# A change to a kernel

A Trainium2 kernel in raw Bass. Each change is traced through the code before it is run; then its result is given, and at the end why.

## The inputs

From the reference program:

~~~python
kernel_name = 'mk_perceiver_d2_seqx_r8_123c5b'
~~~

The reference program's inputs, by name, type and shape:

~~~text
x: float32 [64, 64, 128]
ctx_768: float32 [64, 128, 96]
mask_BxS2_bk0: bool [64, 128]
L0_xattn_ln_x_g: float32 [96]
L0_xattn_ln_x_b: float32 [96]
L0_xattn_ln_l_g: float32 [128]
L0_xattn_ln_l_b: float32 [128]
L0_xattn_qn_g: float32 [64]
L0_xattn_kn_g: float32 [64]
L0_xattn_Wq: float32 [128, 128]
L0_xattn_Wkv: float32 [256, 96]
L0_xattn_Wlkv: float32 [256, 128]
L0_xattn_Wo: float32 [128, 128]
L0_xattn_bo: float32 [128]
L0_attn_W_qkv: float32 [384, 128]
L0_ffn_ln_g: float32 [128]
L0_ffn_ln_b: float32 [128]
L0_ffn_bn_g: float32 [128]
L0_ffn_bn_b: float32 [128]
L0_ffn_bn_mean: float32 [128]
L0_ffn_bn_var: float32 [128]
L0_ffn_Wr: float32 [128, 8]
L0_ffn_br: float32 [8]
L0_ffn_W_down: float32 [8, 128, 64]
L0_ffn_b_down: float32 [8, 64]
L0_ffn_W_up: float32 [8, 64, 128]
L0_ffn_b_up: float32 [8, 128]
L1_xattn_Wq: float32 [128, 128]
L1_xattn_bq: float32 [128]
L1_xattn_Wk: float32 [96, 128]
L1_xattn_bk: float32 [128]
L1_xattn_Wv: float32 [96, 128]
L1_xattn_bv: float32 [128]
L1_xattn_Wo: float32 [128, 128]
L1_xattn_bo: float32 [128]
L1_attn_global_token: float32 [1, 1, 128]
L1_attn_qkv_w: float32 [384, 128]
L1_attn_proj_w: float32 [128, 128]
L1_attn_proj_b: float32 [128]
L1_ffn_router_w: float32 [8, 128]
L1_ffn_gate_w: float32 [8, 128, 256]
L1_ffn_gate_b: float32 [8, 256]
L1_ffn_up_w: float32 [8, 128, 256]
L1_ffn_up_b: float32 [8, 256]
L1_ffn_down_w: float32 [8, 256, 128]
L1_ffn_down_b: float32 [8, 128]
~~~

## The kernel

This version passes the check below. Parts that the changes do not touch are left out, as marked.

~~~python
from contextlib import ExitStack
import concourse.bass as bass
from concourse import mybir
ALU = mybir.AluOpType
ACT = mybir.ActivationFunctionType
F32 = mybir.dt.float32
BF16 = mybir.dt.bfloat16
U8 = mybir.dt.uint8
AX_X = mybir.AxisListType.X
P = 128
B, S, C = 64, 64, 128
TILES = B * S // P
M, CC = 128, 96
G = 4
GW = G * P
GROUPS = TILES // G
EPS = 1e-5
RMS_EPS = 1e-8
NEG = -1e30
HD0 = 64
NK0 = M + S
HP, HD = 8, 8
SC0 = HD0 ** -0.5
SC1 = C ** -0.5
SC4 = 16 ** -0.5
SC5 = HD ** -0.5
E = 8
H0 = 64
CH0 = E * H0 // P
FC = 2
PAIR_TURNS = TILES // 2
GROUP_TURNS = GROUPS // 2
LNX_G, LNX_B, LNL_G, LNL_B, QN_G, KN_G, FLN_G, FLN_B, BN_G, BN_B, BN_M, BN_V, BQ4, BK4, GTOK = range(15)
BDOWN = 15
GATE_B = BDOWN + CH0
UP_B = GATE_B + E * FC
BV4H = UP_B + E * FC
NCOLS = BV4H + 2
BO0, BO4, BO5 = range(3)
def perceiver_kernel(nc, x, ctx, ctxT, mask, cols, rows, br, iota8, ident, headmask, sel2, qneg, e64, esel,
                     w_kv0, w_qkv0, w_o0, w_qkv1, w_r2, w_down2, w_up2, b_up2,
                     w_q4, w_k4, w_v4, w_o4, w_qkv5, w_o5, w_r6, w_gate6, w_up6, w_down6, b_down6, out):
    with ExitStack() as stack:
        def sb(name, shape, dt=F32):
            return stack.enter_context(nc.sbuf_tensor(name, shape, dt))
        def sem(name):
            return stack.enter_context(nc.semaphore(name))
        def two(name):
            return [sem(f"{name}_{s}") for s in range(2)]
        bank = [[stack.enter_context(nc.psum_tensor(f"bank{s}{i}", [P, 512], F32)) for i in range(2)] for s in range(2)]
        wide = [stack.enter_context(nc.psum_tensor(f"wide{s}", [P, 2, 512], F32)) for s in range(2)]
        x_sb = sb("x_sb", [P, TILES * C])
        ctx_sb = sb("ctx_sb", [P, B * CC])
# ... lines 54 to 56 left out
        mean = sb("mean", [P, TILES])
        rstd = sb("rstd", [P, TILES])
        cmean = sb("cmean", [P, B])
        crstd = sb("crstd", [P, B])
        st_a = sb("st_a", [P, B])
        st_b = sb("st_b", [P, B])
        st_c = sb("st_c", [P, B])
        st_d = sb("st_d", [P, B])
        st_v = sb("st_v", [P, B])
        neg_half = sb("neg_half", [P, B])
        cols_sb = sb("cols_sb", [P, NCOLS])
        rows_sb = sb("rows_sb", [P, 3, C])
        br_sb = sb("br_sb", [B, E])
        iota_sb = sb("iota_sb", [P, E])
        id_sb = sb("id_sb", [P, P])
        hm_sb = sb("hm_sb", [P, 2 * HP])
        sel2_sb = sb("sel2_sb", [2, P], BF16)
        qneg_sb = sb("qneg_sb", [1, P], BF16)
        e64_sb = sb("e64_sb", [1, 4 * (S + 1)], BF16)
        esel_sb = sb("esel_sb", [E, E * H0])
        mask_sb = sb("mask_sb", [2, TILES * M], U8)
        mneg = sb("mneg", [2, TILES * M], BF16)
        wkv0 = sb("wkv0", [CC, 2 * C])
        wqkv0 = sb("wqkv0", [P, 3 * C])
        wo0 = sb("wo0", [P, C])
        wqkv1 = sb("wqkv1", [P, 3 * C])
        wr2 = sb("wr2", [P, E])
        wdown2 = sb("wdown2", [P, E * H0])
        wup2 = sb("wup2", [P, CH0, C])
# ... lines 86 to 97 left out
        gq0 = sb("gq0", [P, 1])
        bq4s = sb("bq4s", [P, 1])
        def col(i):
            return cols_sb[:, i:i + 1]
        def pairs(name, shape, dt=F32):
            return [sb(f"{name}{s}", shape, dt) for s in range(2)]
# ... lines 104 to 112 left out
        loaded = sem("loaded")
        consts = sem("consts")
        vec = sem("vec")
        stat_var = sem("stat_var")
        stat_rstd = sem("stat_rstd")
        x_done = sem("x_done")
        block = stack.enter_context(nc.Block())
        loads = [(x_sb[:, :].rearrange("p (t c) -> p t c", c=C), x), (ctx_sb[:, :].rearrange("p (b c) -> p b c", c=CC), ctx),
                 (cols_sb[:, :], cols), (rows_sb[:, :, :], rows), (br_sb[:, :], br), (iota_sb[:, :], iota8),
                 (id_sb[:, :], ident), (hm_sb[:, :], headmask), (sel2_sb[:, :], sel2), (qneg_sb[:, :], qneg),
                 (e64_sb[:, :], e64), (esel_sb[:, :], esel), (mask_sb[:, :], mask), (wkv0[:, :], w_kv0),
                 (wqkv0[:, :], w_qkv0), (wo0[:, :], w_o0)]
        later = [(wqkv1[:, :], w_qkv1), (wr2[:, :], w_r2), (wdown2[:, :], w_down2), (wup2[:, :, :], w_up2),
                 (bup2[:, :], b_up2), (wq4[:, :], w_q4), (wk4[:, :], w_k4), (wv4[:, :], w_v4), (wo4[:, :, :], w_o4),
                 (wqkv5[:, :], w_qkv5), (wo5[:, :, :], w_o5), (wr6[:, :], w_r6), (wgate6[:, :, :], w_gate6),
                 (wup6[:, :, :], w_up6), (wdown6[:, :, :], w_down6), (bdown6[:, :], b_down6)]
        LOADED = 16 * len(loads)
        loaded_later = sem("loaded_later")
        LATER = 16 * len(later)
# ... lines 132 to 176 left out
        xg = pairs("xg", [P, 2, S + 1])
# ... lines 178 to 209 left out
        d_ones, d_gtok, d_bq = sem("d_ones"), sem("d_gtok"), sem("d_bq")
# ... lines 211 to 216 left out
        st = stats[:, :].rearrange("p (t k) -> p t k", k=6)
        cst = cstats[:, :].rearrange("p (t k) -> p t k", k=6)
        KX = S + 1
        def xt(tile, n=1):
            return x_sb[:, bass.ds(tile * C, n * C)]
        def spread(ap, n):
            return ap.unsqueeze(len(ap.shape)).to_broadcast(list(ap.shape) + [n])
        def live(c):
            return 0 <= c < B
        def live_tile(i):
            return 0 <= i < TILES
        def run_tiles(eng, slot):
            for c in range(-1, 5):
                slot(0, c)
            with eng.Fori(0, 6) as t:
                for c in range(5, 9):
                    slot(t, c)
            for c in range(29, TILES + 5):
                slot(0, c)
        def run_slots(eng, k, slot):
            first = k * (B // 4)
            for c in range(-3, 6):
                slot(first, c)
            with eng.Fori(first, first + 13) as t:
                for c in range(6, 10):
                    slot(t, c)
            for c in range(6 + 13 * 4, B + 6):
                slot(first, c)
        @block.sync
        def _(sp):
            for dst, src in loads:
                sp.dma_start(dst, src).then_inc(loaded, 16)
            for dst, src in later:
                sp.dma_start(dst, src).then_inc(loaded_later, 16)
            for s in range(2):
                sp.dma_start(ctxT_s[s][:, :], ctxT[:, s * 2 * M:(s + 1) * 2 * M]).then_inc(d_ctx[s], 16)
            with sp.Fori(1, PAIR_TURNS) as t:
                for s in range(2):
                    sp.wait_ge(d_vp, 2 * t + s - 1)
                    sp.dma_start(ctxT_s[s][:, :], ctxT[:, bass.ds((2 * t + s) * 2 * M, 2 * M)]).then_inc(d_ctx[s], 16)
            with sp.Fori(0, GROUPS) as g:
                sp.wait_ge(f_upd, g + 1)
                sp.dma_start(out[:, bass.ds(g * G, G), :],
                             xt(g * G, G).rearrange("p (t c) -> p t c", c=C)).then_inc(stored, 16)
            sp.wait_ge(stored, 16 * GROUPS)
        @block.gpsimd
        def _(pool):
            nc.gpsimd.memset(neg_half[:, :], -0.5).then_inc(consts, 1)
            pool.wait_ge(consts, 1)
            def power(n, dst, width):
                pool.wait_ge(stat_var, n)
                nc.gpsimd.tensor_tensor(dst, st_v[:, 0:width], neg_half[:, 0:width], ALU.pow).then_inc(stat_rstd, 1)
            pool.wait_ge(loaded_later, LATER)
            power(1, rstd[:, :], TILES)
            power(2, crstd[:, :], B)
            def pool_tile_slot(t, c):
                u = 4 * t + c
                if live_tile(c):
                    pool.wait_ge(a_normed, u + 1)
                    nc.gpsimd.tensor_tensor(xt(u), xt(u), rows_sb[:, BO0, :], ALU.add).then_inc(a_xb, 1)
                    pool.wait_ge(a_raw, u + 1)
                    nc.gpsimd.tensor_tensor(sq[c % 2][:, 0:256], qkl[c % 4][:, 0:256], qkl[c % 4][:, 0:256], ALU.mult)
                    pool.wait_ge(a_vals, u + 1)
                    nc.gpsimd.tensor_tensor(sq[c % 2][:, 256:512].rearrange("p (b k) -> p b k", b=2),
                                            kvc[c % 4][:, :, 0:P], kvc[c % 4][:, :, 0:P], ALU.mult).then_inc(a_sq, 1)
                    pool.wait_ge(a_ssm, u + 1)
                    nc.gpsimd.tensor_tensor(sm[c % 2][:, 16:24], sm[c % 2][:, 8:16], neg_half[:, 0:8],
                                            ALU.pow).then_inc(a_rk, 1)
            run_tiles(pool, pool_tile_slot)
            power(3, rstd[:, :], TILES)
            for s in range(2):
                nc.gpsimd.memset(pbd[s], 0.0).then_inc(b_zero, 1)
            power(4, rstd[:, :], TILES)
            pool.wait_ge(c_route, 1)
            nc.gpsimd.tensor_tensor(rt[:, 1:2], rt[:, 0:1], neg_half[:, 0:1], ALU.pow).then_inc(c_exp, 1)
            pool.wait_ge(c_spread_s, 1)
            with pool.Fori(0, GROUP_TURNS) as t:
                for s in range(2):
                    g = 2 * t + s
                    pool.wait_ge(c_h, 2 * CH0 * t + s + 1)
                    nc.gpsimd.tensor_copy(ctok[s].rearrange("p (b q) -> p b q", q=S),
                                          spread(coefT[:, bass.ds(g * 2 * G, 2 * G)], S)).then_inc(c_tok, 1)
            for k, bo, n in ((0, BO4, 5), (1, BO5, 6)):
                power(n, rstd[:, :], TILES)
                if k == 0:
                    for s in range(2):
                        nc.gpsimd.memset(vaug[s][:, :, :, 16:17], 1.0).then_inc(d_ones, 1)
                        nc.gpsimd.memset(on4[s][:, HP * HD:P], 0.0).then_inc(d_ones, 1)
                def pool_slot(t, c):
                    u, b, here = 4 * t + c, c % 2, 2 * t + c // 2
                    par = (c // 2 + 1) % 2
# ... lines 308 to 312 left out
                    if live_tile(c // 2 + 1):
# ... lines 314 to 316 left out
                        nc.gpsimd.tensor_tensor(
                            big[par][:, b, :, :],
                            xT[par][:, 256 + b * S:256 + (b + 1) * S].unsqueeze(1).to_broadcast([P, 2 * HP, S]),
                            spread(hm_sb[:, :], S), ALU.mult).then_inc(d_qm, 1)
                    if b == 1 and live_tile(c // 2 + 2):
                        pool.wait_ge(d_normed, here + 3)
                        tile = here + 2 - k * TILES
                        nc.gpsimd.tensor_tensor(xt(tile), xt(tile), rows_sb[:, bo, :], ALU.add).then_inc(d_xb, 1)
                run_slots(pool, k, pool_slot)
            power(7, rstd[:, :], TILES)
        @block.scalar
        def _(act):
            ID, EXP = ACT.Identity, ACT.Exp
            act.wait_ge(loaded, LOADED)
            act.wait_ge(loaded_later, LATER)
            act.wait_ge(vec, 2)
            def act_tile_slot(t, c):
                u, s = 4 * t + c, c % 2
                if live_tile(c):
                    act.wait_ge(a_turned, u + 1)
                    nc.scalar.activation(lnT[s], T1_ps[:, 0:P], ID, bias=col(LNL_B), scale=col(LNL_G))
                    nc.scalar.activation(cnT[s][0:CC, :], T1_ps[0:CC, P:3 * P], ID, bias=cols_sb[0:CC, LNX_B:LNX_B + 1],
                                         scale=cols_sb[0:CC, LNX_G:LNX_G + 1]).then_inc(a_lnT, 1)
                if live_tile(c - 4):
                    act.wait_ge(a_pT, u - 3)
                    nc.scalar.activation(pT0[s][:, 0:2 * P], T3_ps[:, 0:2 * P], ID)
                    nc.scalar.activation(pT0[s][0:S, 2 * P:4 * P], T3_ps[0:S, 2 * P:4 * P], ID).then_inc(a_pTs, 1)
                if live_tile(c - 3):
                    act.wait_ge(a_nmx, u - 2)
                    q = (c - 3) % 2
                    for h in range(2):
                        ins = nc.scalar.activation(p0[q][:, h, :], S0_ps[:, h, 0:NK0], EXP,
                                                   bias=sm[q][:, 24 + h:25 + h], scale=1.0,
                                                   accum_out=sm[q][:, 26 + h:27 + h])
                    ins.then_inc(a_exp, 1)
                if live_tile(c - 2):
                    act.wait_ge(a_qkT, u - 1)
                    nc.scalar.activation(qT0[s], T2_ps[:, 0:P], ID, scale=gq0[:, 0:1])
                    nc.scalar.activation(kT0[s], T2_ps[:, P:4 * P], ID).then_inc(a_qTs, 1)
                if live_tile(c - 4):
                    act.wait_ge(a_oT, u - 3)
                    nc.scalar.activation(oT0[s], OY_ps[:, 0:P], ID).then_inc(a_oTs, 1)
                if live_tile(c):
                    act.wait_ge(a_proj, u + 1)
                    nc.scalar.activation(kvc[c % 4], KV_ps, ID).then_inc(a_vals, 1)
# ... lines 362 to 455 left out
            with act.Fori(0, GROUPS) as g:
                act.wait_ge(f_wT, g + 1)
                nc.scalar.activation(wTs, wide[1][0:E, 0, :], ID).then_inc(f_wTs, 1)
                for k in range(E * FC):
                    act.wait_ge(f_gu, E * FC * g + k + 1)
                    nc.scalar.activation(sg[k % 2], bank[k % 2][0][:, :], ACT.Silu,
                                         bias=col(GATE_B + k)).then_inc(f_silu, 1)
        @block.vector
        def _(dve):
            SUB, MUL, ADD, MAX = ALU.subtract, ALU.mult, ALU.add, ALU.max
            v = nc.vector
            done = [0]
            def link(ins):
                done[0] += 1
                ins.then_inc(vec, 1)
                dve.wait_ge(vec, done[0])
            def variance(src, mean_dst, n, a, b):
                link(v.tensor_tensor(st_a[:, 0:n], src[:, :, 1], src[:, :, 4], ADD))
                link(v.tensor_scalar(mean_dst, st_a[:, 0:n], 0.5, None, MUL))
                link(v.tensor_tensor(st_b[:, 0:n], src[:, :, 1], src[:, :, 4], SUB))
                link(v.tensor_tensor(st_c[:, 0:n], src[:, :, 2], src[:, :, 5], ADD))
                link(v.scalar_tensor_tensor(st_d[:, 0:n], st_b[:, 0:n], 0.25, st_b[:, 0:n], MUL, MUL))
                width = C if n == TILES else CC
                link(v.scalar_tensor_tensor(st_a[:, 0:n], st_c[:, 0:n], 1.0 / width, st_d[:, 0:n], MUL, ADD))
                done[0] += 1
                v.tensor_scalar(st_v[:, 0:n], st_a[:, 0:n], a, b, MUL, ADD).then_inc(vec, 1)
                dve.wait_ge(vec, done[0])
                v.tensor_scalar(st_a[:, 0:1], st_v[:, 0:1], 1.0, None, MUL).then_inc(stat_var, 1)
            TWICE = (1.0 + EPS, EPS * EPS)
            ONCE = (1.0, EPS)
            def normalise(dst, tile, n, normed):
                for j in range(n):
                    ins = v.tensor_scalar(dst[:, j, :], xt(tile + j), mean[:, bass.ds(tile + j, 1)],
                                          rstd[:, bass.ds(tile + j, 1)], SUB, MUL)
                ins.then_inc(normed, 1)
            dve.wait_ge(loaded, LOADED)
            dve.wait_ge(loaded_later, LATER)
            link(v.tensor_scalar(mneg[:, :], mask_sb[:, :], -1.0, -NEG, ADD, MUL))
            done[0] += 1
            v.scalar_tensor_tensor(gq0[:, :], col(QN_G), SC0, col(KN_G), MUL, MUL).then_inc(vec, 1)
            dve.wait_ge(vec, done[0])
            v.tensor_scalar(bq4s[:, :], col(BQ4), SC4, None, MUL).then_inc(d_bq, 1)
            for s in range(2):
                v.tensor_copy(xg[s][:, :, 0:1], spread(col(GTOK), 2).rearrange("p a b -> p b a")).then_inc(d_gtok, 1)
            for i in range(TILES):
                link(v.bn_stats(st[:, i, :], xt(i)))
            variance(st, mean[:, :], TILES, *TWICE)
            for i in range(B):
                link(v.bn_stats(cst[:, i, :], ctx_sb[:, i * CC:(i + 1) * CC]))
            dve.wait_ge(stat_rstd, 1)
            variance(cst, cmean[:, :], B, *ONCE)
            dve.wait_ge(stat_rstd, 2)
            def dve_tile_slot(t, c):
                u, s = 4 * t + c, c % 2
                if live_tile(c - 3):
                    dve.wait_ge(a_scores, u - 2)
                    q = 1 - s
                    v.tensor_reduce(sm[q][:, 24:26], S0_ps[:, :, 0:NK0], AX_X, MAX, negate=True).then_inc(a_nmx, 1)
                if live_tile(c + 1):
                    tile, q = u + 1, 1 - s
                    if live_tile(c - 1):
                        dve.wait_ge(a_turned, u)
                    for b in range(2):
                        v.tensor_scalar(xn[q][:, 1 + b, 0:CC], ctx_sb[:, bass.ds((2 * tile + b) * CC, CC)],
                                        cmean[:, bass.ds(2 * tile + b, 1)], crstd[:, bass.ds(2 * tile + b, 1)], SUB, MUL)
                    normalise(xn[q], tile, 1, a_normed)
                if live_tile(c - 3):
                    q = 1 - s
                    dve.wait_ge(a_exp, u - 2)
                    v.reciprocal(sm[q][:, 28:30], sm[q][:, 26:28]).then_inc(a_rden, 1)
                    dve.wait_ge(a_rden, u - 2)
                    for h in range(2):
                        ins = v.tensor_scalar(p0[q][:, h, :], p0[q][:, h, :], sm[q][:, 28 + h:29 + h], None, MUL)
                    ins.then_inc(a_pn, 1)
                if live_tile(c):
                    dve.wait_ge(a_proj, u + 1)
                    v.tensor_copy(qkl[c % 4][:, 0:256], QL_ps[:, 0:256])
                    v.tensor_copy(qkl[c % 4][0:S, 256:512], QL_ps[0:S, 256:512]).then_inc(a_raw, 1)
                if live_tile(c - 4):
                    dve.wait_ge(a_y, u - 3)
                    dve.wait_ge(a_xb, u - 3)
                    v.tensor_tensor(xt(u - 4), OY_ps[:, P:2 * P], xt(u - 4), ADD).then_inc(a_upd, 1)
                if live_tile(c - 1):
                    q = 1 - s
                    dve.wait_ge(a_rk, u)
                    if live_tile(c - 3):
                        dve.wait_ge(a_qkT, u - 2)
                    v.tensor_tensor(qk0[q][:, 0:256].rearrange("p (h d) -> p h d", d=HD0),
                                    qkl[(c - 1) % 4][:, 0:256].rearrange("p (h d) -> p h d", d=HD0),
                                    spread(sm[q][:, 16:20], HD0), MUL)
                    v.tensor_tensor(qk0[q][:, 256:512].rearrange("p (b h d) -> p b h d", b=2, d=HD0),
                                    kvc[(c - 1) % 4][:, :, 0:P].rearrange("p b (h d) -> p b h d", d=HD0),
                                    spread(sm[q][:, 20:24].rearrange("p (b h) -> p b h", b=2), HD0), MUL).then_inc(a_qkn, 1)
                if live_tile(c - 4):
                    dve.wait_ge(a_upd, u - 3)
                    v.bn_stats(stats[:, bass.ds((u - 4) * 6, 6)], xt(u - 4))
                if live_tile(c):
                    dve.wait_ge(a_sq, u + 1)
                    v.tensor_reduce(sm[s][:, 0:8], sq[s].rearrange("p (h d) -> p h d", d=HD0), AX_X, ADD).then_inc(a_ss, 1)
                    dve.wait_ge(a_ss, u + 1)
                    v.tensor_scalar(sm[s][:, 8:16], sm[s][:, 0:8], 1.0 / HD0, RMS_EPS * RMS_EPS, MUL, MAX).then_inc(a_ssm, 1)
            run_tiles(dve, dve_tile_slot)
            link(v.memset(st_a[:, 0:1], 0.0))
            variance(st, mean[:, :], TILES, *ONCE)
            dve.wait_ge(stat_rstd, 3)
            with dve.Fori(0, GROUP_TURNS) as t:
                for s in range(2):
                    normalise(xn[s], (2 * t + s) * G, G, b_normed)
                for s in range(2):
# ... lines 565 to 594 left out
                    dve.wait_ge(b_upd, 2 * t + s + 1)
                    for j in range(G):
                        v.bn_stats(stats[:, bass.ds((g * G + j) * 6, 6)], xt(g * G + j))
            link(v.memset(st_a[:, 0:1], 0.0))
            variance(st, mean[:, :], TILES, *TWICE)
            dve.wait_ge(stat_rstd, 4)
            with dve.Fori(0, GROUP_TURNS) as t:
                for s in range(2):
                    normalise(xn[s], (2 * t + s) * G, G, c_normed)
                for s in range(2):
                    g = 2 * t + s
                    dve.wait_ge(c_z, 2 * t + s + 1)
                    v.tensor_reduce(zsum[:, bass.ds(g * 2 * G, 2 * G)],
                                    feat_T[:, bass.ds(g * GW, GW)].rearrange("p (b q) -> p b q", q=S), AX_X, ADD)
            v.tensor_scalar(rt[:, 0:1], col(BN_V), EPS, None, ADD).then_inc(c_route, 1)
            dve.wait_ge(c_exp, 1)
            link(v.tensor_scalar(rt[:, 2:3], col(BN_G), rt[:, 1:2], None, MUL))
            link(v.scalar_tensor_tensor(rt[:, 3:4], col(BN_M), rt[:, 2:3], col(BN_B), MUL, SUB))
            link(v.tensor_scalar(rt[:, 4:5], rt[:, 2:3], 1.0 / S, None, MUL))
            v.tensor_scalar(zbn[:, :], zsum[:, :], rt[:, 4:5], rt[:, 3:4], MUL, SUB).then_inc(c_zsum, 1)
            dve.wait_ge(c_logits, 1)
            link(v.tensor_tensor(lg[:, :], bank[0][0][0:B, 0:E], br_sb[:, :], ADD))
# ... lines 617 to 626 left out
            dve.wait_ge(c_spread, 1)
            v.tensor_copy(cspr[:, :], bank[1][0][:, 0:CH0 * B]).then_inc(c_spread_s, 1)
            dve.wait_ge(c_spread_s, 1)
            with dve.Fori(0, GROUP_TURNS) as t:
                for c in range(CH0):
                    for s in range(2):
                        g = 2 * t + s
                        dve.wait_ge(c_relu, 2 * (CH0 * t + c) + s + 1)
                        v.tensor_tensor(hr[s][:, c, :].rearrange("p (b q) -> p b q", q=S),
                                        hr[s][:, c, :].rearrange("p (b q) -> p b q", q=S),
                                        spread(cspr[:, bass.ds(c * B + g * 2 * G, 2 * G)], S), MUL).then_inc(c_hm, 1)
                for s in range(2):
                    g = 2 * t + s
                    dve.wait_ge(c_y, 2 * t + s + 1)
                    v.tensor_tensor(xt(g * G, G), wide[s][:, 0, :], xt(g * G, G), ADD).then_inc(c_upd, 1)
                for s in range(2):
                    g = 2 * t + s
                    dve.wait_ge(c_upd, 2 * t + s + 1)
                    for j in range(G):
                        v.bn_stats(stats[:, bass.ds((g * G + j) * 6, 6)], xt(g * G + j))
            link(v.memset(st_a[:, 0:1], 0.0))
            variance(st, mean[:, :], TILES, *ONCE)
            dve.wait_ge(stat_rstd, 5)
            dve.wait_ge(d_ones, 4)
            for k in range(2):
                keys = (M, KX)[k]
                def dve_slot(t, c):
                    u, b, here = 4 * t + c, c % 2, 2 * t + c // 2
                    sc = S_ps[b][:, :, 0:4 * keys].rearrange("p c (h k) -> p c h k", h=4)
# ... lines 656 to 679 left out
                        dve.wait_ge(d_upd, 2 * t + (c - 7) // 2 + 1)
                        tile = 2 * t + (c - 7) // 2 - k * TILES
                        v.bn_stats(stats[:, bass.ds(tile * 6, 6)], xt(tile))
                run_slots(dve, k, dve_slot)
                link(v.memset(st_a[:, 0:1], 0.0))
                variance(st, mean[:, :], TILES, *ONCE)
                dve.wait_ge(stat_rstd, 6 + k)
            with dve.Fori(0, GROUP_TURNS) as t:
                for s in range(2):
                    normalise(xn[s], (2 * t + s) * G, G, f_normed)
                for s in range(2):
                    dve.wait_ge(f_logits, 2 * t + s + 1)
                    v.tensor_scalar(rl_all[:, bass.ds((2 * t + s) * G * E, G * E)], bank[s][1][:, 0:G * E], 1.0, None, MUL).then_inc(f_logits_s, 1)
            dve.wait_ge(f_logits_s, GROUPS)
            def best(dst, kd, logits, m):
                link(v.tensor_reduce(m, logits, AX_X, MAX))
                link(v.tensor_tensor(dst, logits, spread(m, E), ALU.is_ge))
                link(v.tensor_tensor(dst, dst, iota_sb[:, :].unsqueeze(1).to_broadcast([P, TILES, E]), MUL))
                link(v.tensor_reduce(kd, dst, AX_X, MAX))
                link(v.tensor_tensor(dst, dst, spread(kd, E), ALU.is_equal))
# ... lines 700 to 715 left out
                def accumulate(e):
                    dve.wait_ge(f_down, E * g + e + 1)
                    dve.wait_ge(f_acc, (E + 1) * g + e + 1)
                    for j in range(G):
                        ins = v.scalar_tensor_tensor(yacc[:, j, :], wide[0][:, e % 2, j * C:(j + 1) * C],
                                                     wst[:, j * E + e:j * E + e + 1], yacc[:, j, :], MUL, ADD)
                    ins.then_inc(f_acc, 1)
# ... lines 723 to 737 left out
        def _(pe):
            mm, ident_ap = nc.tensor.matmul, id_sb[:, :]
            def turn_groups(t, normed, turned, banks):
                for s in range(2):
                    pe.wait_ge(normed, 2 * t + s + 1)
                    for j in range(G):
                        ins = nc.tensor.transpose(banks[s][:, j * P:(j + 1) * P], xn[s][:, j, :], ident_ap)
                    ins.then_inc(turned, 1)
            pe.wait_ge(loaded, LOADED)
            pe.wait_ge(loaded_later, LATER)
            pe.wait_ge(vec, 1)
            def pe_tile_slot(t, c):
                u, s = 4 * t + c, c % 2
                if live_tile(c):
# ... lines 752 to 814 left out
                if live_tile(c - 4):
                    pe.wait_ge(a_oTs, u - 3)
                    mm(OY_ps[:, P:2 * P], oT0[s], wo0[:, :], start=True, stop=True).then_inc(a_y, 1)
            run_tiles(pe, pe_tile_slot)
            with pe.Fori(0, GROUP_TURNS) as t:
                turn_groups(t, b_normed, b_turned, [bank[0][0], bank[1][0]])
                for s in range(2):
                    pe.wait_ge(b_xT, 2 * t + s + 1)
                    mm(wide[s][:, 0, :], wqkv1[:, 0:P], xT[s][:, :], start=True, stop=True)
                    mm(wide[s][:, 1, :], wqkv1[:, P:2 * P], xT[s][:, :], start=True, stop=True).then_inc(b_qk, 1)
                    for j in range(G):
                        ins = mm(bank[s][0][:, j * P:(j + 1) * P], xT[s][:, j * P:(j + 1) * P], wqkv1[:, 2 * P:3 * P],
# ... lines 827 to 972 left out
                def gate_up(k):
                    mm(bank[k % 2][0][:, :], wgate6[:, k, :], xg_T, start=True, stop=True)
                    mm(bank[k % 2][1][:, :], wup6[:, k, :], xg_T, start=True, stop=True).then_inc(f_gu, 1)
                def down(k):
                    e, f = k // FC, k % FC
                    pe.wait_ge(f_h, E * FC * g + k + 1)
                    for j in range(G):
                        ins = mm(wide[0][:, e % 2, j * C:(j + 1) * C], hf[k % 2][:, j * P:(j + 1) * P], wdown6[:, k, :],
                                 start=(f == 0 and j == 0), stop=(f == FC - 1), skip_group_check=True)
                    if f == FC - 1:
                        ins.then_inc(f_down, 1)
# ... lines 984 to 999 left out
def kernel(**inputs):
# ... lines 1001 to 1006 left out
    def column(a):
        c = np.zeros((P, 1), f32)
        c[:a.shape[0], 0] = a
        return c
    vectors = [column(i["L0_xattn_" + n]) for n in ("ln_x_g", "ln_x_b", "ln_l_g", "ln_l_b")]
    vectors += [column(np.tile(i["L0_xattn_" + n], 2)) for n in ("qn_g", "kn_g")]
# ... lines 1013 to 1018 left out
    def heads(w):
        w = w.reshape(HP, 2, HD, C).transpose(0, 2, 1, 3).reshape(HP * HD, 2, C)
        return np.concatenate([w, np.zeros_like(w)])
    part = np.arange(P)
    sel2 = (part[None, :] // S == np.arange(2)[:, None]).astype(bf16)
    qneg = np.where(part % S == S - 1, 0.0, NEG).astype(bf16)[None, :]
    e64 = np.tile(np.arange(S + 1) == S, 4).astype(bf16)[None, :]
# ... lines 1026 to 1056 left out
    args = [nc.dram_tensor(f"in_{k}", a.shape, mybir.dt.from_np(a.dtype), kind="ExternalInput").ap()
            for k, a in arrays.items()]
    out = nc.dram_tensor("out", (P, TILES, C), F32, kind="ExternalOutput").ap()
# ... lines 1060 to 1063 left out
~~~

## The check

Each version is built for the chip and then run in the instruction-level simulator with its race detector on. The run must end, and the outputs must be finite and agree with the reference within bounds. A version can fail by a data race, a semaphore race, a deadlock, NaN or inf, wrong values, a read of memory that it has not written, or a refusal by the build. The simulator fills memory that was never written with NaN and refuses most reads of bytes that still belong to an earlier tile. The race detector takes semaphore waits and drains, with what follows from them, as order. Queue order serves between TensorE's matmuls and transposes, except in the row-tile case below; on another engine it does not order a compute instruction's write after an earlier compute instruction's read, whatever the distance. It also counts as data races, when nothing orders them, two engines on one PSUM bank and 32-partition quadrant, reads included; two matmuls from different row tiles of one tiling mode into one bank and quadrant; and two Pool instructions in which different Q7 cores both read or both write the same 16 partitions, the cores being counted from each operand's start partition. A wait on an engine's compute instruction covers its earlier compute instructions. Most reads of SBUF or PSUM bytes last written under another tensor's name are refused, padding included.

## Change 1, to the kernel above

~~~diff
--- before.py
+++ after.py
@@ -28,6 +28,9 @@
 H0 = 64
 CH0 = E * H0 // P
 FC = 2
+CHUNKS = 4
+CT = TILES // CHUNKS
+EARLY = TILES - CT
 PAIR_TURNS = TILES // 2
 GROUP_TURNS = GROUPS // 2
 LNX_G, LNX_B, LNL_G, LNL_B, QN_G, KN_G, FLN_G, FLN_B, BN_G, BN_B, BN_M, BN_V, BQ4, BK4, GTOK = range(15)
@@ -62,7 +65,8 @@
         st_b = sb("st_b", [P, B])
         st_c = sb("st_c", [P, B])
         st_d = sb("st_d", [P, B])
-        st_v = sb("st_v", [P, B])
+        st_v = sb("st_v", [P, TILES])
+        cst_v = sb("cst_v", [P, B])
         neg_half = sb("neg_half", [P, B])
         cols_sb = sb("cols_sb", [P, NCOLS])
         rows_sb = sb("rows_sb", [P, 3, C])
@@ -113,16 +117,20 @@
         loaded = sem("loaded")
         consts = sem("consts")
         vec = sem("vec")
+        mask_ready, scale_ready = sem("mask_ready"), sem("scale_ready")
+        chunk_loaded = [sem(f"chunk_loaded_{i}") for i in range(CHUNKS)]
         stat_var = sem("stat_var")
         stat_rstd = sem("stat_rstd")
         x_done = sem("x_done")
         block = stack.enter_context(nc.Block())
-        loads = [(x_sb[:, :].rearrange("p (t c) -> p t c", c=C), x), (ctx_sb[:, :].rearrange("p (b c) -> p b c", c=CC), ctx),
-                 (cols_sb[:, :], cols), (rows_sb[:, :, :], rows), (br_sb[:, :], br), (iota_sb[:, :], iota8),
-                 (id_sb[:, :], ident), (hm_sb[:, :], headmask), (sel2_sb[:, :], sel2), (qneg_sb[:, :], qneg),
-                 (e64_sb[:, :], e64), (esel_sb[:, :], esel), (mask_sb[:, :], mask), (wkv0[:, :], w_kv0),
-                 (wqkv0[:, :], w_qkv0), (wo0[:, :], w_o0)]
-        later = [(wqkv1[:, :], w_qkv1), (wr2[:, :], w_r2), (wdown2[:, :], w_down2), (wup2[:, :, :], w_up2),
+        chunks = [(x_sb[:, i * CT * C:(i + 1) * CT * C].rearrange("p (t c) -> p t c", c=C), x[:, i * CT:(i + 1) * CT, :],
+                   ctx_sb[:, i * 2 * CT * CC:(i + 1) * 2 * CT * CC].rearrange("p (b c) -> p b c", c=CC),
+                   ctx[:, i * 2 * CT:(i + 1) * 2 * CT, :]) for i in range(CHUNKS)]
+        loads = [(cols_sb[:, :], cols), (id_sb[:, :], ident), (wkv0[:, :], w_kv0), (wqkv0[:, :], w_qkv0),
+                 (rows_sb[:, :, :], rows), (mask_sb[:, :], mask), (sel2_sb[:, :], sel2), (wo0[:, :], w_o0)]
+        later = [(wqkv1[:, :], w_qkv1), (wr2[:, :], w_r2), (br_sb[:, :], br), (iota_sb[:, :], iota8),
+                 (hm_sb[:, :], headmask), (qneg_sb[:, :], qneg), (e64_sb[:, :], e64), (esel_sb[:, :], esel),
+                 (wdown2[:, :], w_down2), (wup2[:, :, :], w_up2),
                  (bup2[:, :], b_up2), (wq4[:, :], w_q4), (wk4[:, :], w_k4), (wv4[:, :], w_v4), (wo4[:, :, :], w_o4),
                  (wqkv5[:, :], w_qkv5), (wo5[:, :, :], w_o5), (wr6[:, :], w_r6), (wgate6[:, :, :], w_gate6),
                  (wup6[:, :, :], w_up6), (wdown6[:, :, :], w_down6), (bdown6[:, :], b_down6)]
@@ -225,27 +233,42 @@
             return 0 <= c < B
         def live_tile(i):
             return 0 <= i < TILES
-        def run_tiles(eng, slot):
+        def nothing(c):
+            pass
+        def run_tiles(eng, slot, before=nothing):
             for c in range(-1, 5):
+                before(c)
                 slot(0, c)
+            before(5)
             with eng.Fori(0, 6) as t:
                 for c in range(5, 9):
                     slot(t, c)
+            before(29)
             for c in range(29, TILES + 5):
                 slot(0, c)
-        def run_slots(eng, k, slot):
+        def run_slots(eng, k, slot, before=nothing):
             first = k * (B // 4)
             for c in range(-3, 6):
                 slot(first, c)
+            before(6)
             with eng.Fori(first, first + 13) as t:
                 for c in range(6, 10):
                     slot(t, c)
+            before(58)
             for c in range(6 + 13 * 4, B + 6):
                 slot(first, c)
+        def stat_chunk(i):
+            return 2 * i + 1
+        def stat_early(stage):
+            return 2 * CHUNKS + 2 * stage + 1
         @block.sync
         def _(sp):
-            for dst, src in loads:
-                sp.dma_start(dst, src).then_inc(loaded, 16)
+            for i, (x_dst, x_src, c_dst, c_src) in enumerate(chunks):
+                sp.dma_start(x_dst, x_src).then_inc(chunk_loaded[i], 16)
+                sp.dma_start(c_dst, c_src).then_inc(chunk_loaded[i], 16)
+                if i == 0:
+                    for dst, src in loads:
+                        sp.dma_start(dst, src).then_inc(loaded, 16)
             for dst, src in later:
                 sp.dma_start(dst, src).then_inc(loaded_later, 16)
             for s in range(2):
@@ -263,12 +286,18 @@
         def _(pool):
             nc.gpsimd.memset(neg_half[:, :], -0.5).then_inc(consts, 1)
             pool.wait_ge(consts, 1)
-            def power(n, dst, width):
+            def power(n, dst, var):
                 pool.wait_ge(stat_var, n)
-                nc.gpsimd.tensor_tensor(dst, st_v[:, 0:width], neg_half[:, 0:width], ALU.pow).then_inc(stat_rstd, 1)
-            pool.wait_ge(loaded_later, LATER)
-            power(1, rstd[:, :], TILES)
-            power(2, crstd[:, :], B)
+                nc.gpsimd.tensor_tensor(dst, var, neg_half[:, 0:var.shape[1]], ALU.pow).then_inc(stat_rstd, 1)
+            def power_chunk(i):
+                power(stat_chunk(i), rstd[:, i * CT:(i + 1) * CT], st_v[:, i * CT:(i + 1) * CT])
+                power(stat_chunk(i) + 1, crstd[:, 2 * i * CT:2 * (i + 1) * CT], cst_v[:, 2 * i * CT:2 * (i + 1) * CT])
+            def power_early(stage):
+                power(stat_early(stage), rstd[:, 0:EARLY], st_v[:, 0:EARLY])
+            def power_last(stage):
+                power(stat_early(stage) + 1, rstd[:, EARLY:TILES], st_v[:, EARLY:TILES])
+            pool.wait_ge(loaded, LOADED)
+            power_chunk(0)
             def pool_tile_slot(t, c):
                 u = 4 * t + c
                 if live_tile(c):
@@ -282,11 +311,18 @@
                     pool.wait_ge(a_ssm, u + 1)
                     nc.gpsimd.tensor_tensor(sm[c % 2][:, 16:24], sm[c % 2][:, 8:16], neg_half[:, 0:8],
                                             ALU.pow).then_inc(a_rk, 1)
-            run_tiles(pool, pool_tile_slot)
-            power(3, rstd[:, :], TILES)
+            def pool_tile_besides(c):
+                if 0 <= c < CHUNKS - 1:
+                    power_chunk(c + 1)
+                if c == 29:
+                    power_early(0)
+            run_tiles(pool, pool_tile_slot, pool_tile_besides)
+            pool.wait_ge(loaded_later, LATER)
+            power_last(0)
             for s in range(2):
                 nc.gpsimd.memset(pbd[s], 0.0).then_inc(b_zero, 1)
-            power(4, rstd[:, :], TILES)
+            power_early(1)
+            power_last(1)
             pool.wait_ge(c_route, 1)
             nc.gpsimd.tensor_tensor(rt[:, 1:2], rt[:, 0:1], neg_half[:, 0:1], ALU.pow).then_inc(c_exp, 1)
             pool.wait_ge(c_spread_s, 1)
@@ -296,8 +332,9 @@
                     pool.wait_ge(c_h, 2 * CH0 * t + s + 1)
                     nc.gpsimd.tensor_copy(ctok[s].rearrange("p (b q) -> p b q", q=S),
                                           spread(coefT[:, bass.ds(g * 2 * G, 2 * G)], S)).then_inc(c_tok, 1)
-            for k, bo, n in ((0, BO4, 5), (1, BO5, 6)):
-                power(n, rstd[:, :], TILES)
+            power_early(2)
+            power_last(2)
+            for k, bo in ((0, BO4), (1, BO5)):
                 if k == 0:
                     for s in range(2):
                         nc.gpsimd.memset(vaug[s][:, :, :, 16:17], 1.0).then_inc(d_ones, 1)
@@ -322,14 +359,16 @@
                         pool.wait_ge(d_normed, here + 3)
                         tile = here + 2 - k * TILES
                         nc.gpsimd.tensor_tensor(xt(tile), xt(tile), rows_sb[:, bo, :], ALU.add).then_inc(d_xb, 1)
-                run_slots(pool, k, pool_slot)
-            power(7, rstd[:, :], TILES)
+                def pool_besides(c):
+                    if c == 58:
+                        power_early(3 + k)
+                run_slots(pool, k, pool_slot, pool_besides)
+                power_last(3 + k)
         @block.scalar
         def _(act):
             ID, EXP = ACT.Identity, ACT.Exp
             act.wait_ge(loaded, LOADED)
-            act.wait_ge(loaded_later, LATER)
-            act.wait_ge(vec, 2)
+            act.wait_ge(scale_ready, 1)
             def act_tile_slot(t, c):
                 u, s = 4 * t + c, c % 2
                 if live_tile(c):
@@ -464,23 +503,36 @@
         def _(dve):
             SUB, MUL, ADD, MAX = ALU.subtract, ALU.mult, ALU.add, ALU.max
             v = nc.vector
-            done = [0]
+            done, variances = [0], [0]
             def link(ins):
                 done[0] += 1
                 ins.then_inc(vec, 1)
                 dve.wait_ge(vec, done[0])
-            def variance(src, mean_dst, n, a, b):
-                link(v.tensor_tensor(st_a[:, 0:n], src[:, :, 1], src[:, :, 4], ADD))
-                link(v.tensor_scalar(mean_dst, st_a[:, 0:n], 0.5, None, MUL))
-                link(v.tensor_tensor(st_b[:, 0:n], src[:, :, 1], src[:, :, 4], SUB))
-                link(v.tensor_tensor(st_c[:, 0:n], src[:, :, 2], src[:, :, 5], ADD))
-                link(v.scalar_tensor_tensor(st_d[:, 0:n], st_b[:, 0:n], 0.25, st_b[:, 0:n], MUL, MUL))
-                width = C if n == TILES else CC
-                link(v.scalar_tensor_tensor(st_a[:, 0:n], st_c[:, 0:n], 1.0 / width, st_d[:, 0:n], MUL, ADD))
-                done[0] += 1
-                v.tensor_scalar(st_v[:, 0:n], st_a[:, 0:n], a, b, MUL, ADD).then_inc(vec, 1)
-                dve.wait_ge(vec, done[0])
-                v.tensor_scalar(st_a[:, 0:1], st_v[:, 0:1], 1.0, None, MUL).then_inc(stat_var, 1)
+            def variance(src, mean_dst, scaled, lo, hi, width, a, b):
+                src, mean_dst, scaled = src[:, lo:hi, :], mean_dst[:, lo:hi], scaled[:, lo:hi]
+                a_, b_, c_, d_ = [st[:, lo:hi] for st in (st_a, st_b, st_c, st_d)]
+                link(v.memset(a_, 0.0))
+                v.tensor_tensor(a_, src[:, :, 1], src[:, :, 4], ADD)
+                v.tensor_tensor(b_, src[:, :, 1], src[:, :, 4], SUB)
+                link(v.tensor_tensor(c_, src[:, :, 2], src[:, :, 5], ADD))
+                v.tensor_scalar(mean_dst, a_, 0.5, None, MUL)
+                link(v.scalar_tensor_tensor(d_, b_, 0.25, b_, MUL, MUL))
+                link(v.scalar_tensor_tensor(a_, c_, 1.0 / width, d_, MUL, ADD))
+                v.tensor_scalar(scaled, a_, a, b, MUL, ADD).then_inc(stat_var, 1)
+                variances[0] += 1
+                dve.wait_ge(stat_var, variances[0])
+            def variance_early(scale):
+                variance(st, mean, st_v, 0, EARLY, C, *scale)
+            def variance_last(scale):
+                variance(st, mean, st_v, EARLY, TILES, C, *scale)
+            def chunk_stats(i):
+                dve.wait_ge(chunk_loaded[i], 32)
+                for j in range(i * CT, (i + 1) * CT):
+                    v.bn_stats(st[:, j, :], xt(j))
+                variance(st, mean, st_v, i * CT, (i + 1) * CT, C, *TWICE)
+                for j in range(2 * i * CT, 2 * (i + 1) * CT):
+                    v.bn_stats(cst[:, j, :], ctx_sb[:, j * CC:(j + 1) * CC])
+                variance(cst, cmean, cst_v, 2 * i * CT, 2 * (i + 1) * CT, CC, *ONCE)
             TWICE = (1.0 + EPS, EPS * EPS)
             ONCE = (1.0, EPS)
             def normalise(dst, tile, n, normed):
@@ -488,23 +540,10 @@
                     ins = v.tensor_scalar(dst[:, j, :], xt(tile + j), mean[:, bass.ds(tile + j, 1)],
                                           rstd[:, bass.ds(tile + j, 1)], SUB, MUL)
                 ins.then_inc(normed, 1)
+            chunk_stats(0)
             dve.wait_ge(loaded, LOADED)
-            dve.wait_ge(loaded_later, LATER)
-            link(v.tensor_scalar(mneg[:, :], mask_sb[:, :], -1.0, -NEG, ADD, MUL))
-            done[0] += 1
-            v.scalar_tensor_tensor(gq0[:, :], col(QN_G), SC0, col(KN_G), MUL, MUL).then_inc(vec, 1)
-            dve.wait_ge(vec, done[0])
-            v.tensor_scalar(bq4s[:, :], col(BQ4), SC4, None, MUL).then_inc(d_bq, 1)
-            for s in range(2):
-                v.tensor_copy(xg[s][:, :, 0:1], spread(col(GTOK), 2).rearrange("p a b -> p b a")).then_inc(d_gtok, 1)
-            for i in range(TILES):
-                link(v.bn_stats(st[:, i, :], xt(i)))
-            variance(st, mean[:, :], TILES, *TWICE)
-            for i in range(B):
-                link(v.bn_stats(cst[:, i, :], ctx_sb[:, i * CC:(i + 1) * CC]))
-            dve.wait_ge(stat_rstd, 1)
-            variance(cst, cmean[:, :], B, *ONCE)
-            dve.wait_ge(stat_rstd, 2)
+            v.scalar_tensor_tensor(gq0[:, :], col(QN_G), SC0, col(KN_G), MUL, MUL).then_inc(scale_ready, 1)
+            dve.wait_ge(stat_rstd, stat_chunk(0) + 1)
             def dve_tile_slot(t, c):
                 u, s = 4 * t + c, c % 2
                 if live_tile(c - 3):
@@ -554,11 +593,23 @@
                     v.tensor_reduce(sm[s][:, 0:8], sq[s].rearrange("p (h d) -> p h d", d=HD0), AX_X, ADD).then_inc(a_ss, 1)
                     dve.wait_ge(a_ss, u + 1)
                     v.tensor_scalar(sm[s][:, 8:16], sm[s][:, 0:8], 1.0 / HD0, RMS_EPS * RMS_EPS, MUL, MAX).then_inc(a_ssm, 1)
-            run_tiles(dve, dve_tile_slot)
-            link(v.memset(st_a[:, 0:1], 0.0))
-            variance(st, mean[:, :], TILES, *ONCE)
-            dve.wait_ge(stat_rstd, 3)
-            with dve.Fori(0, GROUP_TURNS) as t:
+            def dve_tile_besides(c):
+                if c == 0:
+                    v.tensor_scalar(mneg[:, :], mask_sb[:, :], -1.0, -NEG, ADD, MUL).then_inc(mask_ready, 1)
+                    v.tensor_scalar(bq4s[:, :], col(BQ4), SC4, None, MUL).then_inc(d_bq, 1)
+                    for s in range(2):
+                        v.tensor_copy(xg[s][:, :, 0:1], spread(col(GTOK), 2).rearrange("p a b -> p b a")).then_inc(d_gtok, 1)
+                if 0 <= c < CHUNKS - 1:
+                    chunk_stats(c + 1)
+                if c == 5:
+                    dve.wait_ge(stat_rstd, stat_chunk(CHUNKS - 1) + 1)
+                if c == 29:
+                    variance_early(ONCE)
+            run_tiles(dve, dve_tile_slot, dve_tile_besides)
+            variance_last(ONCE)
+            dve.wait_ge(loaded_later, LATER)
+            dve.wait_ge(stat_rstd, stat_early(0))
+            def self_attention(t):
                 for s in range(2):
                     normalise(xn[s], (2 * t + s) * G, G, b_normed)
                 for s in range(2):
@@ -595,10 +646,14 @@
                     dve.wait_ge(b_upd, 2 * t + s + 1)
                     for j in range(G):
                         v.bn_stats(stats[:, bass.ds((g * G + j) * 6, 6)], xt(g * G + j))
-            link(v.memset(st_a[:, 0:1], 0.0))
-            variance(st, mean[:, :], TILES, *TWICE)
-            dve.wait_ge(stat_rstd, 4)
-            with dve.Fori(0, GROUP_TURNS) as t:
+            with dve.Fori(0, GROUP_TURNS - 1) as t:
+                self_attention(t)
+            variance_early(TWICE)
+            dve.wait_ge(stat_rstd, stat_early(0) + 1)
+            self_attention(GROUP_TURNS - 1)
+            variance_last(TWICE)
+            dve.wait_ge(stat_rstd, stat_early(1))
+            def sums(t):
                 for s in range(2):
                     normalise(xn[s], (2 * t + s) * G, G, c_normed)
                 for s in range(2):
@@ -606,6 +661,10 @@
                     dve.wait_ge(c_z, 2 * t + s + 1)
                     v.tensor_reduce(zsum[:, bass.ds(g * 2 * G, 2 * G)],
                                     feat_T[:, bass.ds(g * GW, GW)].rearrange("p (b q) -> p b q", q=S), AX_X, ADD)
+            with dve.Fori(0, GROUP_TURNS - 1) as t:
+                sums(t)
+            dve.wait_ge(stat_rstd, stat_early(1) + 1)
+            sums(GROUP_TURNS - 1)
             v.tensor_scalar(rt[:, 0:1], col(BN_V), EPS, None, ADD).then_inc(c_route, 1)
             dve.wait_ge(c_exp, 1)
             link(v.tensor_scalar(rt[:, 2:3], col(BN_G), rt[:, 1:2], None, MUL))
@@ -627,7 +686,7 @@
             dve.wait_ge(c_spread, 1)
             v.tensor_copy(cspr[:, :], bank[1][0][:, 0:CH0 * B]).then_inc(c_spread_s, 1)
             dve.wait_ge(c_spread_s, 1)
-            with dve.Fori(0, GROUP_TURNS) as t:
+            def experts(t):
                 for c in range(CH0):
                     for s in range(2):
                         g = 2 * t + s
@@ -644,9 +703,12 @@
                     dve.wait_ge(c_upd, 2 * t + s + 1)
                     for j in range(G):
                         v.bn_stats(stats[:, bass.ds((g * G + j) * 6, 6)], xt(g * G + j))
-            link(v.memset(st_a[:, 0:1], 0.0))
-            variance(st, mean[:, :], TILES, *ONCE)
-            dve.wait_ge(stat_rstd, 5)
+            with dve.Fori(0, GROUP_TURNS - 1) as t:
+                experts(t)
+            variance_early(ONCE)
+            experts(GROUP_TURNS - 1)
+            variance_last(ONCE)
+            dve.wait_ge(stat_rstd, stat_early(2))
             dve.wait_ge(d_ones, 4)
             for k in range(2):
                 keys = (M, KX)[k]
@@ -680,16 +742,24 @@
                         dve.wait_ge(d_upd, 2 * t + (c - 7) // 2 + 1)
                         tile = 2 * t + (c - 7) // 2 - k * TILES
                         v.bn_stats(stats[:, bass.ds(tile * 6, 6)], xt(tile))
-                run_slots(dve, k, dve_slot)
-                link(v.memset(st_a[:, 0:1], 0.0))
-                variance(st, mean[:, :], TILES, *ONCE)
-                dve.wait_ge(stat_rstd, 6 + k)
-            with dve.Fori(0, GROUP_TURNS) as t:
+                def dve_besides(c):
+                    if c == 6:
+                        dve.wait_ge(stat_rstd, stat_early(2 + k) + 1)
+                    if c == 58:
+                        variance_early(ONCE)
+                run_slots(dve, k, dve_slot, dve_besides)
+                variance_last(ONCE)
+                dve.wait_ge(stat_rstd, stat_early(3 + k))
+            def router(t):
                 for s in range(2):
                     normalise(xn[s], (2 * t + s) * G, G, f_normed)
                 for s in range(2):
                     dve.wait_ge(f_logits, 2 * t + s + 1)
                     v.tensor_scalar(rl_all[:, bass.ds((2 * t + s) * G * E, G * E)], bank[s][1][:, 0:G * E], 1.0, None, MUL).then_inc(f_logits_s, 1)
+            with dve.Fori(0, GROUP_TURNS - 1) as t:
+                router(t)
+            dve.wait_ge(stat_rstd, stat_early(4) + 1)
+            router(GROUP_TURNS - 1)
             dve.wait_ge(f_logits_s, GROUPS)
             def best(dst, kd, logits, m):
                 link(v.tensor_reduce(m, logits, AX_X, MAX))
@@ -744,8 +814,6 @@
                         ins = nc.tensor.transpose(banks[s][:, j * P:(j + 1) * P], xn[s][:, j, :], ident_ap)
                     ins.then_inc(turned, 1)
             pe.wait_ge(loaded, LOADED)
-            pe.wait_ge(loaded_later, LATER)
-            pe.wait_ge(vec, 1)
             def pe_tile_slot(t, c):
                 u, s = 4 * t + c, c % 2
                 if live_tile(c):
@@ -815,7 +883,11 @@
                 if live_tile(c - 4):
                     pe.wait_ge(a_oTs, u - 3)
                     mm(OY_ps[:, P:2 * P], oT0[s], wo0[:, :], start=True, stop=True).then_inc(a_y, 1)
-            run_tiles(pe, pe_tile_slot)
+            def pe_tile_besides(c):
+                if c == 3:
+                    pe.wait_ge(mask_ready, 1)
+            run_tiles(pe, pe_tile_slot, pe_tile_besides)
+            pe.wait_ge(loaded_later, LATER)
             with pe.Fori(0, GROUP_TURNS) as t:
                 turn_groups(t, b_normed, b_turned, [bank[0][0], bank[1][0]])
                 for s in range(2):
~~~

### Trace

**Step 1. Inventory, in diff order.**
- Constants: CHUNKS=4, CT=8, EARLY=24 (TILES=32, B=64, GROUP_TURNS=4).
- `st_v` shrinks to [P,32]; `cst_v` [P,64] is new.
- New semaphores: `mask_ready`, `scale_ready`, `chunk_loaded[0..3]`.
- x and ctx loads are split in four. `br`, `iota`, `hm`, `qneg`, `e64`, `esel` move to `later`.
- `run_tiles`/`run_slots` get a `before` hook, called outside the Fori bodies.
- Sync: chunk DMAs, with `loads` after chunk 0.
- Pool: `power` takes a variance slice; power_chunk/early/last are placed in the hooks and outside them; `loaded_later` is waited after the tile stage.
- Scalar: the waits on `loaded_later` and `vec` 2 become `scale_ready` 1.
- Vector: `variance` is rewritten over a column range; `chunk_stats` is new; setup moves into a hook; four loops have their last trip peeled.
- PE: `vec` 1 becomes `mask_ready` at c=3; `loaded_later` moves after the tiles.

**Step 2. DMA chunks.** `x[:, i*CT:(i+1)*CT, :]` is [P,8,128] into columns i·1024..(i+1)·1024. ctx is [P,16,96] into columns i·1536 onward. Four pieces give 4096 and 6144 columns, all of both tensors. Two DMAs share `chunk_loaded[i]`; `dve.wait_ge(chunk_loaded[i], 32)` waits for the full sum of both. The Trainium skill's DMA page says only the full count proves that the data landed, and 32 is the full count here. Pool's first touch of `xt(u)` follows `a_normed`, which the vector engine raises after that wait.

**Step 3. Moved constants.** Is anything now in `later` read in the tile stage? The printed tile code reads cols, rows, mask, gq0, id and wo0, all still in `loads`. `iota_sb` and `br_sb` are read by the vector engine after its `dve.wait_ge(loaded_later, LATER)`; `hm_sb` by Pool after its own. PE waits before stage b, and the scalar engine's later work follows PE semaphores. The hidden part of pe_tile_slot is not printed; its visible matmul uses `wo0`.

**Step 4. Inside `variance`.** Same-engine hazards on VectorE need a wait or an explicit drain; the VectorE page of the Trainium skill says the DRAIN does not make read-after-write safe. `link(v.memset(a_, 0.0))` waits, covering the preceding bn_stats. `a_`, `b_`, `c_` follow; the link on `c_` covers all three. `mean_dst` reads `a_`, and `d_` reads `b_`; the link on `d_` covers the mean read before `a_` is rewritten. That rewrite is linked, `scaled` reads it, then `dve.wait_ge(stat_var, variances[0])` closes. The comprehension's `st` stays local to it. Widths: 128 for x, 96 for ctx, with TWICE and ONCE assigned as before.

**Step 5. Semaphore numbering.** chunk i gives stat_var 2i+1 and 2i+2: 1..8. Stages 0..4 give 9/10, 11/12, 13/14, 15/16, 17/18. Vector order is chunk 0, chunks 1–3 at c=0,1,2, early and last at stage a, then b, experts, k=0, k=1: 18 increments. Pool's power order is identical. `stat_var` and `stat_rstd` each have a single incrementing engine, so no wait on them can be met by a foreign increment.

**Step 6. First trips, deadlock.** Pool waits 1 and 2; the vector's `chunk_stats(0)` needs only DMA. Vector then waits stat_rstd 2, and its slot −1 normalises tile 0. At before(0) vector emits stat_var 3,4 without waiting for Pool; Pool's `power_chunk(1)` consumes them, then serves slot 0. Vector slot 0 waits `a_sq` 1, which Pool reaches after those powers. Vector slot 1 waits `a_rk` 1, from Pool slot 0. c=1 and c=2 repeat with 5..8. No cycle appears.

**Step 7. Which rstd does each normalise read?** Slots −1..4 use tiles 0..5, inside chunk 0 (0..7), covered by stat_rstd 2. Slot 5 uses tile 6, and before(5) waits stat_rstd 8, which covers tiles 6..31 and all of crstd.

**Step 8. Early variance at c=29.** Slot 28 issues the bn_stats of tile 24, so statistics 0..23 exist. Normalise has reached tile 29; tiles 30 and 31 remain. `variance_early` rewrites mean 0:24 and Pool rewrites rstd 0:24, so columns 30 and 31 keep their first values. The earlier rstd reads precede stat_var 9 on the vector queue with waits between. Disjoint.

**Step 9. Reuse of `st_v`.** Could the vector overwrite a slice Pool still reads? Stage 0 writes follow stat_rstd 8. Stage 1 early follows the wait for 9, its last part the wait for 10. Stage 2 follows 11 and 12. Stage 3 follows 13 and, at c=6, 14. Stage 4 follows 15 and, at c=6 with k=1, 16. Every slice is released before rewriting. `cst_v` slices are written once.

**Step 10. Peeled loops.** t=0..2 covers groups 0..5, tiles 0..23: exactly EARLY. After stage a: wait 9, three turns, early variance (11), wait 10, turn 3 on tiles 24..31, last variance (12). In `sums`: wait 11, three turns, wait 12, turn 3. In `experts`, the split adds variance 13 before turn 3 and 14 after. Router: wait 17, then 18. A plain integer t=3 gives the same expressions as the loop variable, as slots with t=0 already do. The middle of self_attention is not printed.

**Step 11. Pool against the peeled loops.** `power_last(0)` needs stat_var 10, emitted before the vector's stage b, so the `pbd` memset comes at the same point as before. `power_early(1)` is satisfied by 11. Pool's `c_tok` loop precedes `power_early(2)`; the vector does not wait for 13 until all experts turns are done. The `vaug`/`on4` memsets still come after the complete experts stage (14).

**Step 12. Slots at c=6 and c=58.** The loop covers c=6..57. At the last trip bn_stats reaches tile (57−7)//2=25, for k=1 too: 2·16+25−32=25. Statistics 0..23 are ready. Pool's printed `d_normed` wait at c=57 is here+3=31 with tile 30, so normalisation is far past 23. The early slots, −3..5, use small tiles, covered by 13 or 15; before(6) waits 14 or 16. Pool produces 14 before entering its slots, and 16 between k=0 and k=1. The hidden slot lines decide nothing that can be settled here.

**Step 13. Mask, scale and other moved writes.** `gq0` is written after `loaded` and signalled by `scale_ready`; the scalar engine waits before its first slot. `mneg` is written at before(0). Would a score matmul in PE slot 2 precede the wait at c=3? The vector's first score wait, `a_scores`, is at c=3 for tile 0, and the scalar engine produces that tile's transposed queries at c=2, behind `a_qkT`; the normalised q/k come from the vector's `a_qkn`, issued in slot 1 after `mneg`. The matmul's own line is left out. `bq4s` and `xg` keep `d_bq` and `d_gtok`.

**Step 14. Build legality.** SBUF changes by +128 bytes a partition net, and six semaphores are added. Pool operands are SBUF only, with widths 8, 16, 24 matched by `neg_half[:, 0:var.shape[1]]`.

**Step 15. Weighing.** No printed line leaves an access unordered or a wait unmet. The riskiest new access is Pool's rewrite of rstd 0:24 while slots are still running; `pool.wait_ge(stat_var, n)` and the disjoint columns 24..31 close it. Remaining doubt lies in unprinted slot lines. The forecast is a pass.

Verdict before the run: it passes the check (chance of passing: 88 in 100).

### Result

The version passed the check.

## Why change 1 passed

A near version failed with a data race:

~~~text
RaceCondition: Single-core race (core 0)
WRITE(st_a) without proper synchronization with prior op READ(st_a) which is DVE instruction #16, but this WRITE is only synchronized with DVE instructions through #15.
Prior Instruction I-1676 : DVE TensorScalarPtr wait:S[vec]>=4 out=[dt.float32@st_v_set:[[32, 128], [1, 8]]] in=[dt.float32@st_a_set:[[64, 128], [1, 8]], 1.00001, 0.00000000010000000000000002] op0=AluOpType.mult reverse0=False op1=AluOpType.add reverse1=False apply_transpose=False is_tensor_scalar_addr=False is_scalar_tensor_tensor=False is_tensor_tensor_scan=False negate_second_output=False  update:S[stat_var]++1
[cut]
~~~

From that version to this one:

~~~diff
--- before.py
+++ after.py
@@ -504,5 +504,5 @@
             SUB, MUL, ADD, MAX = ALU.subtract, ALU.mult, ALU.add, ALU.max
             v = nc.vector
-            done = [0]
+            done, variances = [0], [0]
             def link(ins):
                 done[0] += 1
@@ -520,4 +520,6 @@
                 link(v.scalar_tensor_tensor(a_, c_, 1.0 / width, d_, MUL, ADD))
                 v.tensor_scalar(scaled, a_, a, b, MUL, ADD).then_inc(stat_var, 1)
+                variances[0] += 1
+                dve.wait_ge(stat_var, variances[0])
             def variance_early(scale):
                 variance(st, mean, st_v, 0, EARLY, C, *scale)
~~~

The narrowest place is scratch `st_a`, reused between back-to-back `variance` calls. In `chunk_stats(0)` the x call uses columns 0:8 and the ctx call columns 0:16. The last op of the x call, `v.tensor_scalar(scaled, a_, a, b, MUL, ADD)`, reads `st_a`; the ctx call opens by writing it with `link(v.memset(a_, 0.0))`. A link waits only after its own op, so it does not protect that memset.

The closing `dve.wait_ge(stat_var, variances[0])` does. The near version lacked it. Its message names the reader as instruction #16, with `wait:S[vec]>=4` and 8 columns of `st_a`. The recount agrees: 8 bn_stats plus 7 ops make 15, and that tensor_scalar is the 16th. Order reached only #15. The writing op is cut off, but it can only be the ctx call's memset: that is the next write to `st_a`, and every later one comes after that memset's own link wait, which also covers #16.

The deciding rule is the stated check: queue order on an engine other than TensorE does not order a compute instruction's write after an earlier compute instruction's read. The Trainium skill states the stale read-after-write case for VectorE, not this write-after-read, so what the near version would do on a chip is not settled here. In the kernel before the change, `dve.wait_ge(vec, done[0])` after the `st_v` write protected the same read.

The trace in hindsight. The forecast was right. Step 4 decided it: `dve.wait_ge(stat_var, variances[0])` "closes" the call. It never named the hazard that line prevents, the next call's memset over `st_a`; step 15 put the greatest risk on `rstd` instead.

Step 3 is false in one item: "gq0, id and wo0, all still in `loads`". `gq0` is in no DMA list; the vector engine computes it from `cols_sb`, and step 13 rightly has it written after `loaded`. The other counts hold: 18 `stat_var` increments, 24 early tiles, +128 bytes, six semaphores.

Steps 3, 10, 12 and 13 leave parts on unprinted lines. The pass settles those doubts for the simulator only.

To carry over. When a VectorE helper that reuses scratch buffers is changed to run back to back on overlapping columns, check that a wait covers its last scratch read before the next call's first write; a wait issued after that write comes too late.
